# A change to a kernel

A Trainium2 kernel in raw Bass. Each change is traced through the code before it is run; then its result is given, and at the end why.

## The inputs

The reference program's inputs, by name, type and shape:

~~~text
L0_attn_x: float32 [1, 2048, 128]
L0_attn_Wqkv: float32 [128, 384]
L0_attn_Wproj: float32 [128, 128]
L0_ffn_Wqkv: float32 [6, 128, 3072]
L0_ffn_q_scale: float32 [6, 64]
L0_ffn_k_scale: float32 [6, 64]
L0_ffn_Wo: float32 [6, 1024, 128]
L0_ffn_ln_g: float32 [6, 128]
L0_ffn_ln_b: float32 [6, 128]
L0_ffn_W1: float32 [6, 128, 682]
L0_ffn_b1: float32 [6, 682]
L0_ffn_W2: float32 [6, 341, 128]
L0_ffn_b2: float32 [6, 128]
~~~

## The kernel

This version passes the check below. Parts that the changes do not touch are left out, as marked.

~~~python
from contextlib import ExitStack
import concourse.bass as bass
from concourse import mybir
F32 = mybir.dt.float32
BF16 = mybir.dt.bfloat16
I32 = mybir.dt.int32
ALU = mybir.AluOpType
ACT = mybir.ActivationFunctionType
AX_X = mybir.AxisListType.X
P = 128
TILE = 128
WINDOW = 32
DH = 64
PAIRS = 8
HALVES = 2
PPH = PAIRS // HALVES
HEADS_PER_HALF = 2 * PPH
BANK = 512
DEPTH = 6
HIDDEN = 341
HCH = [(0, 128), (128, 128), (256, HIDDEN - 256)]
QK_SCALE = 8.0
EPS = 1e-5
NEWTON = 3
ROOT_STEPS = 3 + 3 * NEWTON
def bass_macaron(nc, x_t, w_qkv, w_o, w_1, w_2, vecs, qk_scales, trig, rebase, mask, ident, causal,
                 a_wqkv, a_wproj, out_t):
    T = x_t.shape[1]
    TILES = T // TILE
    CHUNKS = T // BANK
    ctx = ExitStack()
    with ctx:
        def sb(name, shape, dt=F32):
            return ctx.enter_context(nc.sbuf_tensor(name, shape, dt))
        def sem(name):
            return ctx.enter_context(nc.semaphore(name))
        banks = [ctx.enter_context(nc.psum_tensor(f"bank{i}", [P, BANK], F32)) for i in range(8)]
        proj = banks[0:2]
        tran = banks[2:4]
        score = banks[4:6]
        outp = banks[6:8]
        wqkv = sb("wqkv", [P, 3 * PAIRS * P])
        wo = sb("wo", [P, PAIRS, P])
        w1 = sb("w1", [P, 2 * HIDDEN])
        w2 = sb("w2", [P, 3, P])
        vec = sb("vec", [P, 9])
        qks = sb("qks", [P, 4, DH])
        trig_sb = sb("trig_sb", [P, 4, TILES, DH])
        tab = sb("tab", [P, 4, TILES, DH])
        reb = sb("reb", [P, 1])
        maskb = sb("maskb", [P, 2, P], BF16)
        identb = sb("identb", [P, P], BF16)
        identf = sb("identf", [P, P])
        causalb = sb("causalb", [P, P], BF16)
        mean_w = sb("mean_w", [P, P])
        awqkv = sb("awqkv", [P, 3 * P])
        awproj = sb("awproj", [P, P])
        xm = sb("xm", [P, T])
        xT = sb("xT", [P, T])
        xA = sb("xA", [P, T + 1])
        xB = sb("xB", [P, T + 1])
        xq = sb("xq", [P, TILE])
        xv = sb("xv", [P, TILE])
        raw = sb("raw", [P, 2 * HALVES, BANK])
        sq = sb("sq", [P, HALVES, BANK])
        ssq = sb("ssq", [P, 2 * HALVES, HEADS_PER_HALF])
        root_s = sb("root_s", [P, 2 * HALVES * HEADS_PER_HALF])
        root_t = sb("root_t", [P, 2 * HALVES * HEADS_PER_HALF])
        rnorm = sb("rnorm", [P, 2 * HALVES, HEADS_PER_HALF])
        sinp = sb("sinp", [P, 2 * HALVES, BANK])
        qk = sb("qk", [P, 2 * HALVES, BANK])
        qz = sb("qz", [P, PAIRS, 4, 2, WINDOW])
        kT = sb("kT", [P, PAIRS, WINDOW + TILE])
        pb = sb("pb", [P, HALVES, BANK])
        mx = sb("mx", [P, HALVES, HEADS_PER_HALF])
        sm = sb("sm", [P, HALVES, HEADS_PER_HALF])
        rinv = sb("rinv", [P, HALVES, HEADS_PER_HALF])
        pT = sb("pT", [P, HALVES, PPH, P])
        v_area = sb("v_area", [P, 2 * HALVES, BANK])
        vt = v_area[:, 0:HALVES, :]
        vs = v_area[:, HALVES:, :]
        oT = sb("oT", [P, PAIRS, TILE])
        xc, xsq = raw[:, 0:2, :], raw[:, 2:4, :]
        xh, xn = sinp[:, 0:2, :], sinp[:, 2:4, :]
        rstd = sb("rstd", [P, BANK // P])
        ffn_area = sb("ffn_area", [P, 6, BANK])
        gate = ffn_area[:, 0:3, :]
        hid = ffn_area[:, 3:6, :]
        ld_const = sem("ld_const")
        ld_qkv, ld_o, ld_ffn, ld_scales = sem("ld_qkv"), sem("ld_o"), sem("ld_ffn"), sem("ld_scales")
        pe_tq, pe_tk, pe_tp = sem("pe_tq"), sem("pe_tk"), sem("pe_tp")
        pe_qk, pe_v, pe_s, pe_o, pe_y = (sem(s) for s in ("pe_qk", "pe_v", "pe_s", "pe_o", "pe_y"))
        act_qz, act_kt, act_pt = sem("act_qz"), sem("act_kt"), sem("act_pt")
        act_raw, act_sq, act_v, act_exp, act_o = (sem(s) for s in ("act_raw", "act_sq", "act_v", "act_exp", "act_o"))
        act_xq, act_xv = sem("act_xq"), sem("act_xv")
        dve_ssq, dve_cos, dve_rope, dve_halo = (sem(s) for s in ("dve_ssq", "dve_cos", "dve_rope", "dve_halo"))
        dve_max, dve_sub, dve_sum, dve_rinv, dve_y = (
            sem(s) for s in ("dve_max", "dve_sub", "dve_sum", "dve_rinv", "dve_y"))
        pool_sin, pool_qk, pool_pn, dve_xb = (sem(s) for s in ("pool_sin", "pool_qk", "pool_pn", "dve_xb"))
        pool_tab, pool_init, pool_vz = sem("pool_tab"), sem("pool_init"), sem("pool_vz")
        pool_held, dve_zero, dve_masks = sem("pool_held"), sem("dve_zero"), sem("dve_masks")
        root_done, f_root, n_root = sem("root_done"), sem("f_root"), sem("n_root")
        v_moved = [sem(f"v_moved{h}") for h in range(HALVES)]
        v_carried = sem("v_carried")
        f_mean, f_xc, f_sq, f_var, f_spread, f_xh, f_xn = (
            sem(s) for s in ("f_mean", "f_xc", "f_sq", "f_var", "f_spread", "f_xh", "f_xn"))
        f_gate, f_up, f_gelu, f_hid, f_down, f_x, f_shift = (
            sem(s) for s in ("f_gate", "f_up", "f_gelu", "f_hid", "f_down", "f_x", "f_shift"))
        n_mean, n_xc, n_sq, n_var, n_spread, n_x, n_shift = (
            sem(s) for s in ("n_mean", "n_xc", "n_sq", "n_var", "n_spread", "n_x", "n_shift"))
        h_x = sem("h_x")
        c_proj, c_evac, c_s, c_max, c_neg, c_exp, c_inv, c_t, c_pt, c_o, c_on, c_ot, c_otc, c_y, c_x = (
            sem(s) for s in ("c_proj", "c_evac", "c_s", "c_max", "c_neg", "c_exp", "c_inv", "c_t", "c_pt",
                             "c_o", "c_on", "c_ot", "c_otc", "c_y", "c_x"))
        out_done = sem("out_done")
        def heads(ap):
            return ap.rearrange("p (h d) -> p h d", d=DH)
        def per_head(ap):
            return ap.unsqueeze(2).broadcast_to([P, HEADS_PER_HALF, DH])
        def over_heads(ap, n=DH):
            return ap.unsqueeze(1).broadcast_to([P, HEADS_PER_HALF, n])
        def tile_steps(eng, step):
            step(0, None, None)
            step(1, 0, None)
            step(2, 1, 0)
            with eng.Fori(3, TILES) as a:
                step(a, a - 1, a - 2)
            step(None, TILES - 1, TILES - 2)
            step(None, None, TILES - 1)
        def glob(layer, t):
            return None if t is None else layer * TILES + t
        def tile_of(buf, t):
            return buf[:, t * TILE:(t + 1) * TILE] if isinstance(t, int) else buf[:, bass.ds(t * TILE, TILE)]
        CNT = CHUNKS
        def pe_attention(pe, L):
            def step(a, b, c):
                na, nb, nq = glob(L, a), glob(L, b), glob(L, c)
                if b is not None:
                    for h in range(HALVES):
                        pe.wait_ge(pool_qk, nb * 4 + (h + 1) + 1)
                        pe.wait_ge(act_kt, nb * 2 + 1)
                        if c is not None:
                            pe.wait_ge(act_pt, nq * 2 + 1)
                        for j in range(PPH):
                            last = nc.tensor.transpose(tran[h][:, j * P:(j + 1) * P],
                                                       qk[:, h, j * P:(j + 1) * P], identf[:, :])
                        last.then_inc(pe_tq, 1)
                if a is not None:
                    pe.wait_ge(act_xq, na + 2)
                    pe.wait_ge(act_sq, na * 4 + 1)
                    if c is not None:
                        pe.wait_ge(act_v, nq * 2 + 1)
                        pe.wait_ge(dve_y, nq + 1)
                    for h in range(HALVES):
                        nc.tensor.matmul(proj[h][:, :], xq[:, :], wqkv[:, h * BANK:(h + 1) * BANK],
                                         start=True, stop=True).then_inc(pe_qk, 1)
                if b is not None:
                    for h in range(HALVES):
                        pe.wait_ge(pool_qk, nb * 4 + (h + 3) + 1)
                        pe.wait_ge(act_qz, nb * 2 + (h + 1) + 1)
                        for j in range(PPH):
                            last = nc.tensor.transpose(tran[h][:, j * P:(j + 1) * P],
                                                       qk[:, 2 + h, j * P:(j + 1) * P], identf[:, :])
                        last.then_inc(pe_tk, 1)
                if a is not None:
                    for h in range(HALVES):
                        pe.wait_ge(act_sq, na * 4 + (h + 1) + 1)
                        nc.tensor.matmul(proj[h][:, :], xq[:, :],
                                         wqkv[:, PAIRS * P + h * BANK:PAIRS * P + (h + 1) * BANK],
                                         start=True, stop=True).then_inc(pe_qk, 1)
                if c is not None:
                    pe.wait_ge(act_xv, nq + 2)
                    for h in range(HALVES):
                        if a is not None:
                            pe.wait_ge(act_sq, na * 4 + (h + 3) + 1)
                        elif b is not None:
                            pe.wait_ge(act_sq, nb * 4 + 4 + 1)
                        if a is None:
                            pe.wait_ge(dve_y, nq + 1)
                            pe.wait_ge(act_v, nq * 2 + 1)
                        nc.tensor.matmul(proj[h][:, :], xv[:, :],
                                         wqkv[:, 2 * PAIRS * P + h * BANK:2 * PAIRS * P + (h + 1) * BANK],
                                         start=True, stop=True).then_inc(pe_v, 1)
                    for h in range(HALVES):
                        pe.wait_ge(pool_pn, nq * 2 + (h + 1) + 1)
                        if b is not None:
                            pe.wait_ge(act_kt, nb * 2 + (h + 1) + 1)
                        else:
                            pe.wait_ge(act_pt, nq * 2 + 1)
                        for j in range(PPH):
                            last = nc.tensor.transpose(tran[h][:, j * P:(j + 1) * P],
                                                       pb[:, h, j * P:(j + 1) * P], identf[:, :])
                        last.then_inc(pe_tp, 1)
                if b is not None:
                    first = 0 if (isinstance(b, int) and b == 0) else 1
                    pe.wait_ge(dve_halo, nb + 2)
                    pe.wait_ge(dve_sub, nb * 2 + 1)
                    if c is not None:
                        pe.wait_ge(act_o, nq * 2 + 1)
                    for h in range(HALVES):
                        pe.wait_ge(act_kt, nb * 2 + (h + 1) + 1)
                        nc.tensor.matmul(score[h][:, :].rearrange("p (j k) -> p j k", k=P), identb[:, :],
                                         maskb[:, first, :].unsqueeze(1).broadcast_to([P, PPH, P]),
                                         start=True, stop=False, skip_group_check=True)
                        for j in range(PPH):
                            for w in range(4):
                                u, wl = divmod(w, 2)
                                pr = h * PPH + j
                                last = nc.tensor.matmul(
                                    score[h][64 * wl:64 * wl + 64, j * P + u * 64:j * P + u * 64 + 64],
                                    qz[:, pr, w, :, :].rearrange("p a q -> p (a q)"),
                                    kT[:, pr, WINDOW * w:WINDOW * w + 64],
                                    start=False, stop=(j == PPH - 1 and w == 3), skip_group_check=True)
                        last.then_inc(pe_s, 1)
                if c is not None:
                    for h in range(HALVES):
                        dst = (outp, score)[h]
                        pe.wait_ge(act_pt, nq * 2 + (h + 1) + 1)
                        pe.wait_ge(act_v, nq * 2 + (h + 1) + 1)
                        pe.wait_ge(v_moved[h], (nq + 1) * 16)
                        if isinstance(c, int) and c == 0:
                            pe.wait_ge(pool_vz, L + 2)
                        else:
                            pe.wait_ge(v_carried, (L * (TILES - 1) + c) * 16)
                        pe.wait_ge(act_o, nq * 2 + 1)
                        if h == 1:
                            pe.wait_ge(dve_sub, (nq + (2 if b is not None else 1)) * 2 + 1)
                        for j in range(PPH):
                            for w in (0, 2, 1, 3):
                                u, wl = divmod(w, 2)
                                src = vt if wl else vs
                                last = nc.tensor.matmul(
                                    dst[u][:, (j * 2 + wl) * 64:(j * 2 + wl) * 64 + 64],
                                    src[64 * u:64 * u + 64, h, j * P:(j + 1) * P],
                                    pT[64 * u:64 * u + 64, h, j, 64 * wl:64 * wl + 64],
                                    start=True, stop=True, skip_group_check=True)
                        last.then_inc(pe_o, 1)
                    for h in range(HALVES):
                        pe.wait_ge(act_o, nq * 2 + (h + 1) + 1)
                        for j in range(PPH):
                            pr = h * PPH + j
                            last = nc.tensor.matmul(proj[0][:, 0:TILE], wo[:, pr, :], oT[:, pr, :],
                                                    start=(pr == 0), stop=(pr == PAIRS - 1))
                    last.then_inc(pe_y, 1)
            pe.wait_ge(ld_qkv, (L + 1) * 16)
            pe.wait_ge(ld_o, (L + 1) * 16)
            tile_steps(pe, step)
        def variance(squares):
            for m in range(BANK // P):
                last = nc.tensor.matmul(proj[0][:, m:m + 1], squares[:, m * P:(m + 1) * P], mean_w[:, 0:1],
                                        start=True, stop=True, skip_group_check=True)
            return last
        def spread_roots():
            for m in range(BANK // P):
                last = nc.tensor.matmul(proj[0][:, m * P:(m + 1) * P], rstd[:, m:m + 1].broadcast_to([P, P]),
                                        identf[:, :], start=True, stop=True, skip_group_check=True)
            return last
        def pe_ffn(pe, L):
            def mean(j):
                if j == 0:
                    pe.wait_ge(dve_y, (L + 1) * TILES + 1)
                    pe.wait_ge(dve_xb, (L + 1) * TILES + 1)
                else:
                    pe.wait_ge(f_xh, L * CNT + j + 1)
                nc.tensor.matmul(proj[0][:, :], mean_w[:, :], xB[:, j * BANK:(j + 1) * BANK],
                                 start=True, stop=True).then_inc(f_mean, 1)
            def var(j):
                pe.wait_ge(f_sq, L * CNT + j + 2)
                variance(xsq[:, j % 2, :]).then_inc(f_var, 1)
            def spread(j):
                pe.wait_ge(f_root, (L * CNT + j + 1) * ROOT_STEPS + 1)
                spread_roots().then_inc(f_spread, 1)
            def up(j, k):
                off, n = HCH[k]
                pe.wait_ge(f_xn, L * CNT + j + 2)
                pe_bank = banks[2 + 2 * k], banks[3 + 2 * k]
                if j > 0:
                    pe.wait_ge(f_hid, (L * CNT + j - 1) * 3 + k + 2)
                nc.tensor.matmul(pe_bank[1][0:n, :], w1[:, HIDDEN + off:HIDDEN + off + n], xn[:, j % 2, :],
                                 start=True, stop=True).then_inc(f_gate, 1)
                nc.tensor.matmul(pe_bank[0][0:n, :], w1[:, off:off + n], xn[:, j % 2, :],
                                 start=True, stop=True).then_inc(f_up, 1)
            def down(j):
                pe.wait_ge(f_x, L * CNT + j + 1)
                for k, (off, n) in enumerate(HCH):
                    pe.wait_ge(f_hid, (L * CNT + j) * 3 + k + 2)
                    last = nc.tensor.matmul(proj[1][:, :], w2[0:n, k, :], hid[0:n, k, :],
                                            start=(k == 0), stop=(k == 2))
                last.then_inc(f_down, 1)
            pe.wait_ge(ld_ffn, (L + 1) * 64)
            mean(0)
            var(0)
            spread(0)
# ... lines 294 to 304 left out
        def act_attention(act, L):
            def step(a, b, c):
                na, nb, nq = glob(L, a), glob(L, b), glob(L, c)
                def parts(kind):
                    for e in (2 * kind, 2 * kind + 1):
                        act.wait_ge(pe_qk, na * 4 + (e + 1) + 1)
                        act.wait_ge(pool_sin, na * 4 + 1)
                        act.wait_ge(dve_cos, na * 4 + 1)
                        nc.scalar.activation(raw[:, e, :], proj[e % 2][:, :], ACT.Copy).then_inc(act_raw, 1)
                        act.wait_ge(dve_ssq, na * 4 + max(0, e - 1) + 1)
                        nc.scalar.activation(sq[:, e % 2, :], proj[e % 2][:, :], ACT.Square).then_inc(act_sq, 1)
                if a is not None:
                    act.wait_ge(pe_qk, na * 4 + 1)
                    nc.scalar.activation(xq[:, :], tile_of(xA, a), ACT.Copy).then_inc(act_xq, 1)
                if c is not None:
                    act.wait_ge(pe_v, nq * 2 + 1)
                    nc.scalar.activation(xv[:, :], tile_of(xA, c), ACT.Copy).then_inc(act_xv, 1)
                if b is not None:
                    for h in range(HALVES):
                        act.wait_ge(pe_tq, nb * 2 + (h + 1) + 1)
                        act.wait_ge(pe_s, nb * 2 + 1)
                        for e in range(2):
                            last = nc.scalar.activation(
                                qz[64 * e:64 * e + 64, h * PPH:(h + 1) * PPH, :, e, :],
                                tran[h][64 * e:64 * e + 64, :].rearrange("p (j w q) -> p j w q", w=4, q=WINDOW),
                                ACT.Copy)
                        last.then_inc(act_qz, 1)
                if a is not None:
                    parts(0)
                if b is not None:
                    act.wait_ge(dve_halo, nb + 2)
                    for h in range(HALVES):
                        act.wait_ge(pe_tk, nb * 2 + (h + 1) + 1)
                        nc.scalar.activation(kT[:, h * PPH:(h + 1) * PPH, WINDOW:],
                                             tran[h][:, :].rearrange("p (j t) -> p j t", t=TILE),
                                             ACT.Copy).then_inc(act_kt, 1)
                if a is not None:
                    parts(1)
                if c is not None:
                    act.wait_ge(pe_o, nq * 2 + 1)
                    if not (isinstance(c, int) and c == 0):
                        act.wait_ge(v_carried, (L * (TILES - 1) + c) * 16)
                    for h in range(HALVES):
                        act.wait_ge(pe_v, nq * 2 + (h + 1) + 1)
                        nc.scalar.activation(vt[:, h, :], proj[h][:, :], ACT.Copy).then_inc(act_v, 1)
                    for h in range(HALVES):
                        act.wait_ge(pe_tp, nq * 2 + (h + 1) + 1)
                        nc.scalar.activation(pT[:, h, :, :].rearrange("p j q -> p (j q)"), tran[h][:, :],
                                             ACT.Copy).then_inc(act_pt, 1)
                if b is not None:
                    for h in range(HALVES):
                        act.wait_ge(dve_sub, nb * 2 + (h + 1) + 1)
                        nc.scalar.activation(pb[:, h, :], pb[:, h, :], ACT.Exp, scale=QK_SCALE)\
                            .then_inc(act_exp, 1)
                if c is not None:
                    act.wait_ge(pe_y, nq + 1)
                    for h in range(HALVES):
                        src = (outp, score)[h]
                        act.wait_ge(pe_o, nq * 2 + (h + 1) + 1)
                        for e in range(2):
                            for u in range(2):
                                last = nc.scalar.activation(
                                    oT[64 * e:64 * e + 64, h * PPH:(h + 1) * PPH, 64 * u:64 * u + 64]
                                    .rearrange("p j (w q) -> p j w q", q=WINDOW),
                                    src[u][64 * e:64 * e + 64, :]
                                    .rearrange("p (j w e q) -> p j w e q", w=2, e=2, q=WINDOW)[:, :, :, e, :],
                                    ACT.Copy)
                        last.then_inc(act_o, 1)
            act.wait_ge(f_shift, L * CNT + 1)
            tile_steps(act, step)
        def act_ffn(act, L):
            act.wait_ge(ld_ffn, (L + 1) * 64)
            def square(j):
                act.wait_ge(f_xc, L * CNT + j + 2)
                if j >= 2:
                    act.wait_ge(f_var, L * CNT + j - 1 + 1)
                nc.scalar.activation(xsq[:, j % 2, :], xc[:, j % 2, :], ACT.Square).then_inc(f_sq, 1)
            square(0)
            for j in range(CHUNKS):
                if j + 1 < CHUNKS:
                    square(j + 1)
                for k, (off, n) in enumerate(HCH):
                    act.wait_ge(f_gate, (L * CNT + j) * 3 + k + 2)
                    if j > 0:
                        act.wait_ge(f_hid, (L * CNT + j - 1) * 3 + k + 2)
                    nc.scalar.activation(gate[0:n, k, :], banks[3 + 2 * k][0:n, :], ACT.Gelu,
                                         bias=vec[0:n, 6 + k:7 + k]).then_inc(f_gelu, 1)
        def shift(dst, src, start, n):
            if isinstance(start, int):
                now, later = slice(start, start + n), slice(start + 1, start + 1 + n)
            else:
                now, later = bass.ds(start, n), bass.ds(start + 1, n)
            nc.vector.tensor_copy(dst[0:64, now], src[0:64, now])
            return nc.vector.tensor_copy(dst[64:P, later], src[64:P, now])
        def inverse_root(dve, src, floor, floor_op, y, done, base):
            w = src.shape[1]
            s_, t_ = root_s[:, 0:w], root_t[:, 0:w]
            nc.vector.tensor_scalar(s_, src, floor, None, floor_op).then_inc(done, 1)
            dve.wait_ge(done, base + 1)
            nc.vector.tensor_scalar(t_.bitcast(I32), s_.bitcast(I32), 1, None, ALU.arith_shift_right)\
                .then_inc(done, 1)
            dve.wait_ge(done, base + 2)
            nc.vector.tensor_scalar(y.bitcast(I32), t_.bitcast(I32), -1.0, float(0x5f3759df), ALU.mult, ALU.add)\
                .then_inc(done, 1)
            for i in range(NEWTON):
                dve.wait_ge(done, base + 3 + 3 * i)
                nc.vector.tensor_tensor(t_, y, y, ALU.mult).then_inc(done, 1)
                dve.wait_ge(done, base + 4 + 3 * i)
                nc.vector.scalar_tensor_tensor(t_, t_, -0.5, s_, ALU.mult, ALU.mult).then_inc(done, 1)
                dve.wait_ge(done, base + 5 + 3 * i)
                nc.vector.scalar_tensor_tensor(y, t_, 1.5, y, ALU.add, ALU.mult).then_inc(done, 1)
        def dve_attention(dve, L):
            def table(i, t):
                return tab[:, i, t, :] if isinstance(t, int) else \
                    tab[:, i, bass.ds(t, 1), :].rearrange("p a d -> p (a d)")
            def cosine_and_sums(t, n, e):
                dve.wait_ge(act_raw, n * 4 + (e + 1) + 1)
                dve.wait_ge((pe_tq, pe_tk)[e // 2], n * 2 + 1)
                nc.vector.tensor_tensor(heads(qk[:, e, :]), heads(raw[:, e, :]), over_heads(table(e // 2 * 2, t)),
                                        ALU.mult).then_inc(dve_cos, 1)
                dve.wait_ge(act_sq, n * 4 + (e + 1) + 1)
                nc.vector.tensor_reduce(ssq[:, e, :], heads(sq[:, e % 2, :]), AX_X, ALU.add).then_inc(dve_ssq, 1)
            def rotate(n, e):
                dve.wait_ge(pool_sin, n * 4 + (e + 1) + 1)
                dve.wait_ge(dve_cos, n * 4 + (e + 1) + 1)
                nc.vector.tensor_tensor(qk[:, e, :], qk[:, e, :], sinp[:, e, :], ALU.add).then_inc(dve_rope, 1)
            def step(a, b, c):
                na, nb, nq = glob(L, a), glob(L, b), glob(L, c)
                if b is not None:
                    dve.wait_ge(pe_s, nb * 2 + 1)
                    if isinstance(b, int) and b == 0:
                        nc.vector.memset(kT[:, :, 0:WINDOW], 0.0).then_inc(dve_halo, 1)
                    else:
                        dve.wait_ge(act_kt, nb * 2 + 1)
                        nc.vector.tensor_scalar(kT[:, :, 0:WINDOW], kT[:, :, TILE:TILE + WINDOW], reb[:, 0:1], None,
                                                ALU.mult).then_inc(dve_halo, 1)
                if a is not None:
# ... lines 442 to 451 left out
                if b is not None:
                    for h in range(HALVES):
                        dve.wait_ge(pe_s, nb * 2 + (h + 1) + 1)
                        dve.wait_ge(dve_sub, nb * 2 + 1)
                        nc.vector.tensor_reduce(mx[:, h, :], heads(score[h][:, :]), AX_X, ALU.max)\
                            .then_inc(dve_max, 1)
                        dve.wait_ge(dve_max, nb * 2 + (h + 1) + 1)
                        dve.wait_ge(pe_tp, nb * 2 + 1)
                        nc.vector.tensor_tensor(heads(pb[:, h, :]), heads(score[h][:, :]), per_head(mx[:, h, :]),
                                                ALU.subtract).then_inc(dve_sub, 1)
                    for h in range(HALVES):
                        dve.wait_ge(act_exp, nb * 2 + (h + 1) + 1)
# ... lines 464 to 469 left out
                if c is not None:
                    dve.wait_ge(pe_y, nq + 2)
                    xt = tile_of(xT, c)
                    nc.vector.tensor_tensor(xt, proj[0][:, 0:TILE], xt, ALU.add).then_inc(dve_y, 1)
                    dve.wait_ge(dve_y, nq + 2)
                    shift(xB, xT, c * TILE, TILE).then_inc(dve_xb, 1)
            dve.wait_ge(pool_tab, L + 2)
# ... lines 477 to 479 left out
            def centre(j):
                dve.wait_ge(f_mean, L * CNT + j + 2)
                if j >= 2:
                    dve.wait_ge(f_xh, L * CNT + j - 1 + 1)
                    dve.wait_ge(f_sq, L * CNT + j - 1 + 1)
                nc.vector.tensor_tensor(xc[:, j % 2, :], xB[:, j * BANK:(j + 1) * BANK], proj[0][:, :],
                                        ALU.subtract).then_inc(f_xc, 1)
            def root(j):
                dve.wait_ge(f_var, L * CNT + j + 2)
                inverse_root(dve, proj[0][:, 0:BANK // P], EPS, ALU.add, rstd[:, :], f_root,
                             (L * CNT + j) * ROOT_STEPS + 1)
            def norm(j):
                dve.wait_ge(f_spread, L * CNT + j + 2)
                if j >= 2:
                    dve.wait_ge(f_xn, L * CNT + j - 1 + 1)
                nc.vector.tensor_tensor(xh[:, j % 2, :], xc[:, j % 2, :], proj[0][:, :], ALU.mult)\
                    .then_inc(f_xh, 1)
                dve.wait_ge(f_xh, L * CNT + j + 2)
                if j >= 2:
                    dve.wait_ge(f_up, (L * CNT + j - 1) * 3 + 1)
                nc.vector.tensor_scalar(xn[:, j % 2, :], xh[:, j % 2, :], vec[:, 0:1], vec[:, 1:2],
                                        ALU.mult, ALU.add).then_inc(f_xn, 1)
# ... lines 502 to 524 left out
        def hold(pool):
            pool.sem_inc(pool_held, 1)
        def fold_scales(pool, k):
            pool.wait_ge(ld_scales, (k + 1) * 16)
            hold(pool)
            for i in range(4):
                last = nc.gpsimd.tensor_tensor(tab[:, i, :, :], trig_sb[:, i, :, :],
                                               qks[:, i, :].unsqueeze(1).broadcast_to([P, TILES, DH]), ALU.mult)
            last.then_inc(pool_tab, 1)
        def pool_attention(pool, L):
            def sine(t, n, e):
                pool.wait_ge(act_raw, n * 4 + (e + 1) + 1)
                pool.wait_ge(dve_rope, n * 4 + 1)
                i = e // 2 * 2 + 1
                tb = tab[:, i, t, :] if isinstance(t, int) else \
                    tab[:, i, bass.ds(t, 1), :].rearrange("p a d -> p (a d)")
                half = DH // 2
                hold(pool)
                for o in range(2):
# ... lines 544 to 548 left out
            def step(a, b, c):
                na, nb, nq = glob(L, a), glob(L, b), glob(L, c)
                if a is not None:
                    for e in range(4):
# ... lines 553 to 559 left out
                if isinstance(b, int) and b == 0:
                    pool.wait_ge(pe_o, nb * 2 + 1)
                    hold(pool)
                    nc.gpsimd.memset(vs[:, :, :], 0.0).then_inc(pool_vz, 1)
# ... lines 564 to 571 left out
        def pool_ffn(pool, L):
            pool.wait_ge(dve_cos, (L + 1) * TILES * 4 + 1)
            fold_scales(pool, L + 1)
        def sp_layer(sp, L, l):
# ... lines 576 to 584 left out
            sp.dma_start(qks[:, :, :], qk_scales[bass.ds(l + 1, 1), :, :].rearrange("a i d -> a (i d)")
                         .broadcast_to([P, 4 * DH]).rearrange("p (i d) -> p i d", d=DH)).then_inc(ld_scales, 16)
            def step(a, b, c):
                if c is None:
                    return
                nq = glob(L, c)
                if isinstance(c, int) and c == 0:
                    sp.wait_ge(pool_vz, L + 2)
                for h in range(HALVES):
                    sp.wait_ge(act_v, nq * 2 + (h + 1) + 1)
                    sp.dma_start(vs[WINDOW:P, h, :], vt[0:P - WINDOW, h, :]).then_inc(v_moved[h], 16)
                if not (isinstance(c, int) and c == TILES - 1):
                    sp.wait_ge(pe_o, nq * 2 + 2 + 1)
                    sp.dma_start(vs[0:WINDOW, :, :], vt[P - WINDOW:P, :, :]).then_inc(v_carried, 16)
            tile_steps(sp, step)
            sp.wait_ge(pe_v, (L + 1) * TILES * 2 + 1)
# ... lines 601 to 605 left out
        def pe_norm(pe, blk):
            for j in range(CHUNKS):
# ... lines 608 to 612 left out
                elif blk == 1:
                    pe.wait_ge(h_x, j + 2)
                    pe.wait_ge(f_xh, DEPTH * CNT + 1)
                else:
                    pe.wait_ge(c_x, TILES + 1)
                nc.tensor.matmul(proj[0][:, :], mean_w[:, :], xm[:, j * BANK:(j + 1) * BANK],
                                 start=True, stop=True).then_inc(n_mean, 1)
                pe.wait_ge(n_sq, n + 2)
                variance(xsq[:, 0, :]).then_inc(n_var, 1)
                pe.wait_ge(n_root, (n + 1) * ROOT_STEPS + 1)
                spread_roots().then_inc(n_spread, 1)
        def act_norm(act, blk):
            for j in range(CHUNKS):
                n = blk * CHUNKS + j
                act.wait_ge(n_xc, n + 2)
                nc.scalar.activation(xsq[:, 0, :], xc[:, 0, :], ACT.Square).then_inc(n_sq, 1)
# ... lines 629 to 643 left out
        def dve_half_step(dve, blk):
            dve.wait_ge(f_x, (blk + 1) * DEPTH * CNT + 1)
            for j in range(CHUNKS):
                s = slice(j * BANK, (j + 1) * BANK)
                nc.vector.scalar_tensor_tensor(xm[:, s], xT[:, s], 0.5, xm[:, s], ALU.mult, ALU.add)\
                    .then_inc(h_x, 1)
# ... lines 650 to 659 left out
        A_SCALE = float(P) ** -0.5
        NQ = 2 * CHUNKS
        NV = TILES // 4
        def groups(i):
            return [(g, min(4, i + 1 - 4 * g)) for g in range(i // 4 + 1)]
        GBASE = [sum(len(groups(m)) for m in range(i)) for i in range(TILES + 1)]
        def pe_causal(pe):
            pe.wait_ge(n_x, 2 * CHUNKS + 1)
            for n in range(NQ + NV):
                if n >= 2:
                    pe.wait_ge(c_evac, n - 1 + 1)
                if n < NQ:
                    kind, j = divmod(n, CHUNKS)
                    last = nc.tensor.matmul(proj[n % 2][:, :], awqkv[:, kind * P:(kind + 1) * P],
                                            xT[:, j * BANK:(j + 1) * BANK], start=True, stop=True)
                else:
                    for m in range(4):
                        t = (n - NQ) * 4 + m
                        last = nc.tensor.matmul(proj[n % 2][:, m * P:(m + 1) * P], xT[:, t * P:(t + 1) * P],
                                                awqkv[:, 2 * P:3 * P], start=True, stop=True,
                                                skip_group_check=True)
                last.then_inc(c_proj, 1)
            pe.wait_ge(c_evac, NQ + NV + 1)
            def scores(i):
                if i >= 1:
                    pe.wait_ge(c_exp, i + 1)
                for g, m in groups(i):
                    diag = g == i // 4
                    last = nc.tensor.matmul(sbank[g][:, 0:m * P], qT2[:, i * P:(i + 1) * P],
                                            kT2[:, g * BANK:g * BANK + m * P], start=True, stop=not diag,
                                            skip_group_check=True)
                    if diag:
                        last = nc.tensor.matmul(sbank[g][:, (m - 1) * P:m * P], identb[:, :], causalb[:, :],
                                                start=False, stop=True, skip_group_check=True)
                last.then_inc(c_s, 1)
            scores(0)
            for i in range(TILES):
# ... lines 697 to 699 left out
                for g, m in groups(i):
# ... lines 701 to 703 left out
                    for e in range(m):
                        last = nc.tensor.transpose(tbank[n % 2][:, e * P:(e + 1) * P],
                                                   p2[:, i % 2, (4 * g + e) * P:(4 * g + e + 1) * P], identf[:, :])
                    last.then_inc(c_t, 1)
                if i >= 1:
                    pe.wait_ge(c_otc, i + 1)
                for g, m in groups(i):
                    pe.wait_ge(c_pt, GBASE[i] + g + 2)
                    for e in range(m):
                        t = 4 * g + e
                        last = nc.tensor.matmul(proj[0][:, 0:P], pt2[:, t, :], v2[:, t, :],
                                                start=(t == 0), stop=(t == i))
                last.then_inc(c_o, 1)
                pe.wait_ge(c_on, i + 2)
                nc.tensor.transpose(proj[0][:, P:2 * P], on2[:, :], identf[:, :]).then_inc(c_ot, 1)
                pe.wait_ge(c_otc, i + 2)
                if i >= 1:
                    pe.wait_ge(c_x, i + 1)
                nc.tensor.matmul(proj[1][:, 0:P], awproj[:, :], ot2[:, :], start=True, stop=True)\
                    .then_inc(c_y, 1)
        def act_causal(act):
            for n in range(NQ + NV):
                act.wait_ge(c_proj, n + 2)
                if n < NQ:
                    kind, j = divmod(n, CHUNKS)
                    dst = (qT2, kT2)[kind][:, j * BANK:(j + 1) * BANK]
                else:
                    dst = v2[:, (n - NQ) * 4:(n - NQ) * 4 + 4, :].rearrange("p t d -> p (t d)")
                nc.scalar.activation(dst, proj[n % 2][:, :], ACT.Copy).then_inc(c_evac, 1)
            for i in range(TILES):
                act.wait_ge(c_neg, i + 2)
# ... lines 735 to 745 left out
        gmax = sb("gmax", [P, 2, 4])
        c_gmax, c_sum = sem("c_gmax"), sem("c_sum")
        def dve_causal(dve):
            def maxima(i):
                dve.wait_ge(c_s, i + 2)
                k = len(groups(i))
                for g, m in groups(i):
                    nc.vector.tensor_reduce(gmax[:, i % 2, g:g + 1], sbank[g][:, 0:m * P], AX_X, ALU.max)\
                        .then_inc(c_gmax, 1)
                dve.wait_ge(c_gmax, GBASE[i + 1] + 1)
                nc.vector.tensor_reduce(st[:, i % 2, 0:1], gmax[:, i % 2, 0:k], AX_X, ALU.max).then_inc(c_max, 1)
                dve.wait_ge(c_max, i + 2)
                nc.vector.tensor_scalar(st[:, i % 2, 1:2], st[:, i % 2, 0:1], -A_SCALE, None, ALU.mult)\
                    .then_inc(c_neg, 1)
# ... lines 760 to 783 left out
        LOADS = 8
        PE_SEMS = [pe_tq, pe_tk, pe_tp, pe_qk, pe_v, pe_s, pe_o, pe_y, f_mean, f_var, f_spread, f_gate, f_up,
                   f_down, n_mean, n_var, n_spread, c_proj, c_s, c_t, c_o, c_ot, c_y]
        ACT_SEMS = [act_xq, act_xv, act_qz, act_kt, act_pt, act_raw, act_sq, act_v, act_exp, act_o, f_sq, f_gelu, n_sq, c_evac,
                    c_exp]
        DVE_SEMS = [dve_ssq, dve_cos, dve_rope, dve_halo, dve_max, dve_sub, dve_sum, dve_rinv, dve_y,
                    dve_xb, dve_zero, root_done, f_root, n_root, f_xc, f_xh, f_xn, f_hid, f_x, f_shift, n_xc, n_x,
                    n_shift, h_x, c_max, c_neg, c_inv, c_pt, c_on, c_otc, c_x, c_gmax, c_sum]
        POOL_SEMS = [pool_sin, pool_qk, pool_pn, pool_tab, pool_init, pool_vz]
        def start_at_one(eng, sems):
            for s in sems:
                eng.sem_inc(s, 1)
        block = ctx.enter_context(nc.Block())
        @block.sync
        def _(sp):
# ... lines 799 to 806 left out
            sp.dma_start(qks[:, :, :], qk_scales[0:1, :, :].rearrange("a i d -> a (i d)")
                         .broadcast_to([P, 4 * DH]).rearrange("p (i d) -> p i d", d=DH)).then_inc(ld_scales, 16)
            sp.dma_start(wqkv[:, :], w_qkv[0, :, :]).then_inc(ld_qkv, 16)
            sp.dma_start(wo[:, :, :], w_o[0, :, :].rearrange("(j r) c -> r j c", r=P)).then_inc(ld_o, 16)
# ... lines 811 to 821 left out
        def _(pool):
            start_at_one(pool, POOL_SEMS)
            nc.gpsimd.memset(mean_w[:, :], 1.0 / P)
            nc.gpsimd.memset(qz[:, :, :, :, :], 0.0).then_inc(pool_init, 1)
            pool.wait_ge(ld_const, LOADS * 16)
            fold_scales(pool, 0)
            for blk in range(2):
                pool.wait_ge(n_shift, (blk + 1) * CHUNKS + 1)
                with pool.Fori(0, DEPTH) as l:
                    pool_attention(pool, l + blk * DEPTH)
                    pool_ffn(pool, l + blk * DEPTH)
# ... lines 833 to 847 left out
        def _(dve):
            start_at_one(dve, DVE_SEMS)
            def no_token_before():
                nc.vector.memset(xA[64:P, 0:1], 0.0)
                nc.vector.memset(xB[64:P, 0:1], 0.0).then_inc(dve_zero, 1)
            no_token_before()
            dve.wait_ge(ld_const, LOADS * 16)
            nc.vector.tensor_copy(identb[:, :], identf[:, :])
            nc.vector.tensor_copy(causalb[:, :], mask32[:, 2, :])
            nc.vector.tensor_copy(maskb[:, :, :], mask32[:, 0:2, :]).then_inc(dve_masks, 1)
            dve_norm(dve, 0)
            for blk in range(2):
# ... lines 860 to 863 left out
                if blk == 0:
# ... lines 865 to 867 left out
                    dve_norm(dve, 2)
        @block.tensor
        def _(pe):
            start_at_one(pe, PE_SEMS)
            pe_norm(pe, 0)
            pe.wait_ge(dve_masks, 1)
            for blk in range(2):
                with pe.Fori(0, DEPTH) as l:
                    pe_attention(pe, l + blk * DEPTH)
                    pe_ffn(pe, l + blk * DEPTH)
                if blk == 0:
                    pe_norm(pe, 1)
                    pe_causal(pe)
                    pe_norm(pe, 2)
def _constants(T):
    import numpy as np
    half = np.arange(0, DH, 2, dtype=np.float32)
    inv_freq = (np.float32(1.0) / np.power(np.float32(10000.0), half / np.float32(DH))).astype(np.float32)
    t = np.arange(T, dtype=np.float32)
    ang = (t[:, None] * inv_freq[None, :]).astype(np.float32).astype(np.float64)
    ang = np.concatenate([ang, ang], -1)
    base = ((half + 0.4 * DH) / (1.4 * DH)).astype(np.float32).astype(np.float64)
    base = np.concatenate([base, base])
    power = (np.arange(T) % TILE - TILE // 2) / (WINDOW // 2)
    scale = base[None, :] ** power[:, None]
    sign = np.where(np.arange(DH) < DH // 2, -1.0, 1.0)[None, :]
    tabs = np.stack([np.cos(ang) * scale, sign * np.sin(ang) * scale, np.cos(ang) / scale, sign * np.sin(ang) / scale])
    trig = tabs.reshape(4, T // TILE, TILE, DH).transpose(2, 0, 1, 3).astype(np.float32)
    rebase = np.tile(base ** (TILE / (WINDOW // 2)), 2)[:, None].astype(np.float32)
    q = np.arange(P) % WINDOW
    wl = np.arange(P) // 64
    j = np.arange(P) % 64
    u = np.arange(P) // 64
    band = (j[None, :] >= q[:, None]) & (j[None, :] <= q[:, None] + WINDOW)
    start = band & ~((wl[:, None] == 0) & (u[None, :] == 0) & (j[None, :] < WINDOW))
    mask = np.where(np.stack([start, band], 1), 0.0, -1e30).astype(np.float32)
    ident = np.eye(P, dtype=np.float32)
    causal = np.where(np.arange(P)[:, None] >= np.arange(P)[None, :], 0.0, -1e30).astype(np.float32)
    return trig, rebase, mask, ident, causal
def kernel(**inputs):
# ... lines 908 to 913 left out
    T = x.shape[1]
    trig, rebase, mask, ident, causal = _constants(T)
    def again(a):
        return np.concatenate([a, a[:1]], 0)
    def swap(a):
        return np.concatenate([a[:, DH // 2:], a[:, :DH // 2]], 1)
    qs, ks = g["L0_ffn_q_scale"], g["L0_ffn_k_scale"]
    scales = again(np.stack([qs, swap(qs), ks, swap(ks)], 1))
# ... lines 922 to 936 left out
    ap = {k: nc.dram_tensor(k + "_dram", v.shape, mb.dt.from_np(v.dtype), kind="ExternalInput").ap() for k, v in arrays.items()}
    out = nc.dram_tensor("out_t_dram", (P, T), mb.dt.float32, kind="ExternalOutput").ap()
# ... lines 939 to 944 left out
~~~

## The check

Each version is built for the chip and then run in the instruction-level simulator with its race detector on. The run must end, and the outputs must be finite and agree with the reference within bounds. A version can fail by a data race, a semaphore race, a deadlock, NaN or inf, wrong values, a read of memory that it has not written, or a refusal by the build. The simulator fills memory that was never written with NaN and refuses most reads of bytes that still belong to an earlier tile. The race detector takes semaphore waits and drains, with what follows from them, as order. Queue order serves between TensorE's matmuls and transposes, except in the row-tile case below; on another engine it does not order a compute instruction's write after an earlier compute instruction's read, whatever the distance. It also counts as data races, when nothing orders them, two engines on one PSUM bank and 32-partition quadrant, reads included; two matmuls from different row tiles of one tiling mode into one bank and quadrant; and two Pool instructions in which different Q7 cores both read or both write the same 16 partitions, the cores being counted from each operand's start partition. A wait on an engine's compute instruction covers its earlier compute instructions. Most reads of SBUF or PSUM bytes last written under another tensor's name are refused, padding included.

## Change 1, to the kernel above

~~~diff
--- before.py
+++ after.py
@@ -98,7 +98,7 @@
             sem(s) for s in ("dve_max", "dve_sub", "dve_sum", "dve_rinv", "dve_y"))
         pool_sin, pool_qk, pool_pn, dve_xb = (sem(s) for s in ("pool_sin", "pool_qk", "pool_pn", "dve_xb"))
         pool_tab, pool_init, pool_vz = sem("pool_tab"), sem("pool_init"), sem("pool_vz")
-        pool_held, dve_zero, dve_masks = sem("pool_held"), sem("dve_zero"), sem("dve_masks")
+        pool_held, pe_held, dve_zero, dve_masks = sem("pool_held"), sem("pe_held"), sem("dve_zero"), sem("dve_masks")
         root_done, f_root, n_root = sem("root_done"), sem("f_root"), sem("n_root")
         v_moved = [sem(f"v_moved{h}") for h in range(HALVES)]
         v_carried = sem("v_carried")
@@ -195,8 +195,6 @@
                     first = 0 if (isinstance(b, int) and b == 0) else 1
                     pe.wait_ge(dve_halo, nb + 2)
                     pe.wait_ge(dve_sub, nb * 2 + 1)
-                    if c is not None:
-                        pe.wait_ge(act_o, nq * 2 + 1)
                     for h in range(HALVES):
                         pe.wait_ge(act_kt, nb * 2 + (h + 1) + 1)
                         nc.tensor.matmul(score[h][:, :].rearrange("p (j k) -> p j k", k=P), identb[:, :],
@@ -214,7 +212,6 @@
                         last.then_inc(pe_s, 1)
                 if c is not None:
                     for h in range(HALVES):
-                        dst = (outp, score)[h]
                         pe.wait_ge(act_pt, nq * 2 + (h + 1) + 1)
                         pe.wait_ge(act_v, nq * 2 + (h + 1) + 1)
                         pe.wait_ge(v_moved[h], (nq + 1) * 16)
@@ -223,17 +220,18 @@
                         else:
                             pe.wait_ge(v_carried, (L * (TILES - 1) + c) * 16)
                         pe.wait_ge(act_o, nq * 2 + 1)
-                        if h == 1:
-                            pe.wait_ge(dve_sub, (nq + (2 if b is not None else 1)) * 2 + 1)
+                        pe.sem_inc(pe_held, 1)
                         for j in range(PPH):
-                            for w in (0, 2, 1, 3):
-                                u, wl = divmod(w, 2)
+                            for wl in range(2):
                                 src = vt if wl else vs
-                                last = nc.tensor.matmul(
-                                    dst[u][:, (j * 2 + wl) * 64:(j * 2 + wl) * 64 + 64],
-                                    src[64 * u:64 * u + 64, h, j * P:(j + 1) * P],
-                                    pT[64 * u:64 * u + 64, h, j, 64 * wl:64 * wl + 64],
-                                    start=True, stop=True, skip_group_check=True)
+                                for e, u in ((0, 0), (1, 1), (0, 1), (1, 0)):
+                                    at = (h * PPH + j) * 2 + wl
+                                    last = nc.tensor.matmul(
+                                        outp[u][64 * e:64 * e + 64, at * WINDOW:(at + 1) * WINDOW],
+                                        src[64 * u:64 * u + 64, h, j * P + e * DH:j * P + (e + 1) * DH],
+                                        pT[64 * u:64 * u + 64, h, j,
+                                           (wl * 2 + e) * WINDOW:(wl * 2 + e + 1) * WINDOW],
+                                        start=True, stop=True, skip_group_check=True)
                         last.then_inc(pe_o, 1)
                     for h in range(HALVES):
                         pe.wait_ge(act_o, nq * 2 + (h + 1) + 1)
@@ -359,16 +357,11 @@
                 if c is not None:
                     act.wait_ge(pe_y, nq + 1)
                     for h in range(HALVES):
-                        src = (outp, score)[h]
                         act.wait_ge(pe_o, nq * 2 + (h + 1) + 1)
-                        for e in range(2):
-                            for u in range(2):
-                                last = nc.scalar.activation(
-                                    oT[64 * e:64 * e + 64, h * PPH:(h + 1) * PPH, 64 * u:64 * u + 64]
-                                    .rearrange("p j (w q) -> p j w q", q=WINDOW),
-                                    src[u][64 * e:64 * e + 64, :]
-                                    .rearrange("p (j w e q) -> p j w e q", w=2, e=2, q=WINDOW)[:, :, :, e, :],
-                                    ACT.Copy)
+                        for u in range(2):
+                            last = nc.scalar.activation(
+                                oT[:, h * PPH:(h + 1) * PPH, 64 * u:64 * u + 64],
+                                outp[u][:, h * 256:(h + 1) * 256].rearrange("p (j q) -> p j q", q=64), ACT.Copy)
                         last.then_inc(act_o, 1)
             act.wait_ge(f_shift, L * CNT + 1)
             tile_steps(act, step)
~~~

### Trace

1. The diff, hunk by hunk.
 - Semaphore line: adds `pe_held`.
 - Scores in `pe_attention`: removes `pe.wait_ge(act_o, nq * 2 + 1)` before the writes of `score[h]` (banks 4, 5).
 - PV head: removes `dst = (outp, score)[h]`.
 - PV body: removes the `h == 1` wait on `dve_sub`, adds `pe.sem_inc(pe_held, 1)`, and replaces 128-column matmuls into `dst[u]` by 64x64 ones into `outp[u]` (banks 6, 7) for both halves.
 - `act_attention`: reads `outp[u][:, h * 256:(h + 1) * 256]` into `oT` in two copies per half instead of four.

2. `pe_held`: is it waited on, or does it need a start value? No printed line waits on it, and it is absent from `PE_SEMS`. It starts at 0 and only grows, just as `pool_held` does through `hold`. No count in any wait changes. Whatever the instruction does to the queue on PE, it can only put PE instructions after earlier PE instructions; it carries nothing from ACT. No deadlock comes from it.

3. The removed `act_o` wait before the scores. It guarded `score[0]` and `score[1]` against ACT still reading the h=1 PV result of an earlier tile. After the change ACT reads only `outp` for `oT`, so that reader is gone. The remaining reader is DVE, through `tensor_reduce` and the subtract. `pe.wait_ge(dve_sub, nb * 2 + 1)`: `dve_sub` starts at 1 and gains 2 per tile, so for nb=3 the wait is for 7, the state after tiles 0 to 2. Those subtracts are after their maxima. This closes.

4. The removed `dve_sub` wait at `h == 1`. It kept PV h=1 off `score` until DVE had finished with the scores of tile b. PV no longer writes banks 4 and 5, so that wait has no object left.

5. New operands, legality. For u=1, e=0: stationary `src[64:128, h, j*128:j*128+64]` is 64 rows by 64 columns, moving `pT[64:128, h, j, ...]` is 64 rows by 32, output `outp[1][0:64, ...]` is 64 partitions by 32 fp32. Both SBUF operands start at partition 64u and the output at 64e, which are 0 or 64; the Trainium skill says the row tile follows the operands' start and the column tile the output's start. The column range is `at * 32` with at from 0 to 15, so 0 to 511, one bank. Nothing is refused here.

6. Row tiles: do two row tiles share a bank? The row tile is u and the bank is `outp[u]`. Order (0,0), (1,1), (0,1), (1,0) puts u=0 only in bank 6 and u=1 only in bank 7. Between h=0 and h=1 the same mapping holds. The row-tile clause is not met by these matmuls.

7. Values. Formerly `pT` columns `64*wl` to `64*wl+64` held (e, q), and the output kept only partitions 64e with the e columns. Now the moving slice is `(wl * 2 + e) * WINDOW`, and the stationary slice is `j * P + e * DH`, so only the useful blocks are formed. They land at column h*256 + j*64 + wl*32 + q. ACT reads columns h*256 onwards as (j, 64), the 64 being (wl, q), into `oT[:, h*4+j, 64u + wl*32 + q]`. Window w = 2u + wl is restored at offset 32w. Each block is one matmul with `start=True`, so clearing bits across the bank loses no sum: the Trainium skill says only bits are cleared, not data. All 128 partitions of each read column are written: e=0 and e=1 both occur for each (u, j, wl). Mapping is sound.

8. Bank sharing between halves, h=0 read against h=1 write. Take nq=0, c=0. `pe_o` starts at 1. PE finishes h=0 and raises it to 2, then goes on to h=1. The waits before h=1 are:
 - `act_pt` >= 3 (both `pT` copies done);
 - `act_v` >= 3;
 - `v_moved[1]` >= 16;
 - `pool_vz` >= L + 2;
 - `act_o` >= 1, the start value.
 None of them is an increment that ACT makes after reading h=0. The `act_o` line stands inside the h loop, but its value `nq * 2 + 1` does not depend on h.

9. ACT's side at nq=0: after the `pT` copies and, where b exists, the two exponentials, it waits `pe_y` >= 1 (start value), then `pe_o` >= nq*2 + 2 = 2 at h=0. It then reads `outp[0][:, 0:256]` and `outp[1][:, 0:256]` on all four quadrants. At that point PE may be writing `outp[0]` and `outp[1]` columns 256 to 511 for h=1, whose completion is `pe_o` = 3. ACT waits for 3 only at its own h=1.

10. Could another chain order the pair? From PE h=1 to the ACT h=0 read: the exponentials wait on `dve_sub` for tile b, which follows `pe_s` of b and the `pe_tp` wait for an earlier tile; PE issues scores b and transposes c before PV, so neither implies PV h=1 is complete. From the ACT h=0 read to PE h=1: the read's increment makes `act_o` = 2nq + 2, first asked for in the `wo` loop, which comes after PV h=1. The PE waits in step 8 all point to ACT instructions earlier than the read, or to DMA and Pool work. The middle trip is alike: nq=5 has PE asking `act_o` >= 11 and ACT asking `pe_o` >= 12, with h=1 ending at 13. The last tile, with a and b None, lacks even the exponentials in between.

11. Do disjoint columns help? The Trainium skill states that TensorE writing and ScalarE reading one bank and quadrant collide whether the bytes are the same or the columns are disjoint. The check counts this as a data race also. Before the change h=0 was in banks 6, 7 and h=1 in banks 4, 5, so this overlap touched separate banks.

12. Remaining places. `outp` next tile: PV h=0 of nq+1 waits `act_o` >= 2nq + 3, after both reads of nq. FFN's `up` with k=2 uses banks 6 and 7 after `mean(0)` waits for all `dve_y`, hence after `pe_y` and the `act_o` waits before it. Left-out parts of `step` on DVE and Pool and of `pe_ffn` do not bear on steps 8 to 10, whose PE and ACT lines are printed whole.

13. Weighing: legality, mapping, counts and the removed waits hold. The one fault is that the h=0 evacuation by ACT and the h=1 PV matmuls by PE use banks 6 and 7 with no order between them, at the very first tile. A PSUM bank conflict is the forecast; no deadlock, and values would be right if the collision did not occur.

Verdict before the run: it fails with a data race (chance of passing: 4 in 100).

### Result

The version failed with a data race.

~~~text
PsumBankConflict: PSUM bank conflict (core 0): Activation READ(bank6) and the earlier PE WRITE(bank6) both use PSUM bank 6, partitions 0-31, and nothing orders them: the earlier instruction is PE instruction #219 and engine Activation is only synchronized with PE instructions through #190.
Prior Instruction I-5338 :  PE Matmult out=[dt.float32@bank6_set+480:[[512, 64], [1, 32]]] in=[dt.float32@pT_set+960:[[1024, 64], [1, 32]], dt.float32@v_area_set+896:[[2048, 64], [1, 64]]] start_tensor_calc=True stop_tensor_calc=True tile_size=(64, 64) tile_position=(0, 0) 
Current Instruction I-1254 : ACT Activation wait:S[pe_o]>=R[Activation_tmp_1119] out=[dt.float32@oT_set:[[1024, 128], [128, 4], [1, 64]]] in=[dt.float32@bank6_set:[[512, 128], [1, 256]], 0, 1, 0] func=ActivationFunctionType.Copy 
~~~

## Trying a fix

Step 8 found it, with step 9. PE #219 writes columns 480 to 511 of `bank6`, the last `e=0, u=0` block of `h=1`. I-1254 reads columns 0 to 255, ordered only through #190, the end of `h=0`. ACT's evacuation must start after both halves' `pe_o`.

~~~diff
--- before.py
+++ after.py
@@ -357,6 +357,6 @@
                 if c is not None:
                     act.wait_ge(pe_y, nq + 1)
-                    for h in range(HALVES):
-                        act.wait_ge(pe_o, nq * 2 + (h + 1) + 1)
+                    act.wait_ge(pe_o, nq * 2 + HALVES + 1)
+                    for h in range(HALVES):
                         for u in range(2):
                             last = nc.scalar.activation(
~~~

With `pe_o` at 2nq + 3, every PV matmul of the tile precedes both reads, in banks 6 and 7 alike. The next PV asks `act_o` for 2nq + 3, after both reads. Deadlock is the new risk, but PE's `h=1` asks only for `pT` and `vt` copies, DMAs and the previous tile's `act_o`, none behind this wait. No later `pe_o` increment can come early. A fault hidden by the first remains possible, though the printed orders hold. Chance of passing: 90 in 100.

The patched version passed the check.

The run confirms that the one moved and raised `pe_o` wait clears the race without a deadlock; it was not run on a chip. This cures the fault and keeps the change, giving up the overlap of the `h=0` evacuation with the `h=1` PV matmuls. A wait on PE before `h=1` for the `h=0` evacuation is another place, so "must start after both halves' `pe_o`" is too strong. "PE's `h=1` asks only for" is false: at `c == 0` it also asks `pool_vz`, a Pool memset not behind this wait.

## Why change 1 failed

The check's rule on a shared bank and quadrant decides this. The Trainium skill (PSUM) says that the chip does not arbitrate: a matmul write against a ScalarE read there raises `PSUM_COLLISION` and can return wrong data, disjoint columns included. An overlap on a chip would do harm (not run). Before the change, `dst = (outp, score)[h]` gave the two halves different banks, so the same staggered waits were enough.

The trace in hindsight. Steps 8 and 9 decided it, and they hold. Step 10's middle trip recounts correctly: for nq=5 the values are 11, 12 and 13. Step 11 supplied the rule about disjoint columns. The patched version keeps the tiling, the new operands, `pe_held` and the removed `score` waits, so its pass settles the doubts of steps 2 to 7 for the check. Step 12 set aside DVE, Pool and `pe_ffn` lines that are not printed, but the deciding PE and ACT lines are printed. No second fault showed.

To carry over. When results that alternated between PSUM banks are packed into one bank, recheck each per-half wait: disjoint columns do not separate the accesses of two engines, reads included, to the same bank and quadrant.
